# A change to a kernel

A Trainium2 kernel in raw Bass for eight cores. Each change is traced through the code before it is run; then its result is given, and at the end why.

## The inputs

From the reference program:

~~~python
kernel_name = 'mk_seq_postln_d2_jaxref_r8_5086c0'
~~~

The reference program's inputs, by name, type and shape, before any split over the cores:

~~~text
L0_attn_x: float32 [16, 256, 128]
L0_attn_log_A: float32 [128, 32]
L0_attn_B_w: float32 [32, 128]
L0_attn_B_b: float32 [32]
L0_attn_C_w: float32 [32, 128]
L0_attn_C_b: float32 [32]
L0_attn_D_skip: float32 [128]
L0_attn_dt_w: float32 [128, 128]
L0_attn_dt_b: float32 [128]
L0_ffn_w_freq_real: float32 [128, 128]
L0_ffn_w_freq_imag: float32 [128, 128]
L0_ffn_bias: float32 [128]
L1_attn_xk: float32 [4, 128, 128]
L1_attn_xv: float32 [4, 128, 128]
L1_attn_time_decay: float32 [128, 1]
L1_attn_time_first: float32 [128, 1]
L1_attn_time_mix_k: float32 [1, 1, 128]
L1_attn_time_mix_v: float32 [1, 1, 128]
L1_attn_time_mix_r: float32 [1, 1, 128]
L1_attn_Wk: float32 [128, 128]
L1_attn_Wv: float32 [128, 128]
L1_attn_Wr: float32 [128, 128]
L1_attn_Wo: float32 [128, 128]
L1_ffn_w_gate: float32 [352, 128]
L1_ffn_w_up: float32 [352, 128]
L1_ffn_w_down: float32 [128, 352]
~~~

## The kernel

This version passes the check below. Parts that the changes do not touch are left out, as marked.

~~~python
from contextlib import ExitStack
import numpy as np
import concourse.bass as bass
from concourse import mybir
F32 = mybir.dt.float32
BF16 = mybir.dt.bfloat16
I32 = mybir.dt.int32
ALU = mybir.AluOpType
ACT = mybir.ActivationFunctionType
AX = mybir.AxisListType
CORES = 8
P = 128
BATCH, SEQ = 16, 256
NSEQ = BATCH // CORES
T = NSEQ * SEQ
NT = T // P
TPS = SEQ // P
NST = 32
DL = P // NST
NG = P // DL
QD = P // 32
FF = 352
FCH = [(0, 128), (128, 128), (256, 96)]
NFT = len(FCH)
QB = 16
WGU = 2 * NFT * P
WQN = WGU + FF
LN_EPS = 1e-5
K_CLAMP, K_EPS = 60.0, 1e-8
EXP_MASK = 0x7F800000
X_STEPS = 9
LEAD = 3
HALF_DOWN = 1.0 - 2.0 ** -24
MAGIC = 1.5 * 2.0 ** 22
(V_DTB, V_BB, V_CB, V_D, V_DECAY, V_FIRST, V_MK, V_MV, V_MR, V_BIAS, V_LOGA) = range(11)
NV = V_LOGA + NG
F_DT = NV
F_ID4 = F_DT + P
F_S0 = F_ID4 + 32
F_BC = F_S0 + QD * DL
F_X = F_BC + 2 * NST
F_RED = F_X + T
F_ID = F_RED + 60
F_END = F_ID + P
F_SECOND = F_X + SEQ
(W_FR, W_FI, W_COS, W_SIN, W_NSIN, W_K, W_V, W_R, W_O, W_CEN, W_G) = range(11)
NW = W_CEN + 1
(C_LAM0, C_FIRST, C_LAM, C_EPS, C_D1, C_1MK, C_1MV, C_1MR) = range(8)
NGL = NG // QD
NF, NM = 2, 6
NB, NH = 4, 8
ITEMS = [((g, g + 1), s) for s in range(NSEQ) for g in range(0, NG, 2)]
NI = len(ITEMS)
N0 = NI // NSEQ
BATCHES = [[i, i + 1] for i in range(0, NI, 2)]
BATCH_OF = [b for b, items in enumerate(BATCHES) for _ in items]
B0 = BATCH_OF[N0 - 1] + 1
RED_LAG = 5
VEC_READS = (NI - 1,)
READ_COUNT = [sum(j not in VEC_READS for j in range(i + 1)) for i in range(NI)]
READ_COUNT_V = [sum(j in VEC_READS for j in range(i + 1)) for i in range(NI)]
DT_BANK, U_BANK = (0, 1), (2, 3, 4)
Y_BANK = (5, 6)
NU_BANK = len(U_BANK)
Z_BANK, B_BC, C_BC = 1, 7, 4
PREP_BANK = 7
UNITS = [(0, 0, TPS)] + [(1, t, 1) for t in range(TPS)]
NU = len(UNITS)
TILES_TO = [s * TPS + t0 + n for s, t0, n in UNITS]
UNIT_OF = [u for u, (_, _, n) in enumerate(UNITS) for _ in range(n)]
A_BANK, B_BANK = (7, 0, 2), (4, 1, 3)
V_BANK, V_COL = (Y_BANK[0], A_BANK[1], A_BANK[2]), (0, SEQ, SEQ)
G_BANK, UP_BANK = (7, 4, 0, 2), (5, 6, 1, 3)
def build(nc, first_in, mats, wq_in, out):
    with ExitStack() as ctx:
        def sb(name, shape, dt=F32):
            return ctx.enter_context(nc.sbuf_tensor(name, shape, dt))
        def sem(name):
            return ctx.enter_context(nc.semaphore(name))
        def sems(name, n=NU):
            return [sem(f"{name}{i}") for i in range(n)]
        first = sb("first", [P, F_END])
        vec, w_dt, id4, w_bc = first[:, 0:NV], first[:, F_DT:F_DT + P], first[:, F_ID4:F_S0], first[:, F_BC:F_X]
        id_first = first[:, F_S0:F_BC]
        xt, red, ident = first[:, F_X:F_RED], first[:, F_RED:F_ID], first[:, F_ID:F_END]
        bc_rep = sb("bc_rep", [P, 2, DL, NST])
        mat = sb("mat", [P, NW + 1, P])
        wq = sb("wq", [P, WQN])
        idle = sb("idle", [P, T], BF16)
        cst = sb("cst", [P, 8])
        asc = sb("asc", [P, NG])
        zeros = sb("zeros", [P, SEQ])
        lam_row = sb("lam_row", [P, SEQ])
        nhalf = sb("nhalf", [P, TPS])
        diag = sb("diag", [P, P])
# ... lines 96 to 104 left out
        wmix = sb("wmix", [P, 6, P])
        wgT = sb("wgT", [P, FF])
        wuT = sb("wuT", [P, FF])
        wdT = sb("wdT", [P, len(FCH), P])
        wn = sb("wn", [P, WQN])
        wp = sb("wp", [P, WQN])
# ... lines 111 to 125 left out
        def both(name, shape, dt=F32):
            return [sb(f"{name}{s}", shape, dt) for s in range(NSEQ)]
# ... lines 128 to 134 left out
        x2T = both("x2T", [P, SEQ + 1])
        kc = both("kc", [P, SEQ])
        kce = both("kce", [P, SEQ])
        kv = both("kv", [P, SEQ])
        kve = both("kve", [P, SEQ])
        sk = both("sk", [P, SEQ + 1])
# ... lines 141 to 155 left out
        def tiles(name, shape, dt=F32):
            return [sb(f"{name}{t}", shape, dt) for t in range(NT)]
# ... lines 158 to 163 left out
        hri = tiles("hri", [P, FF // QB])
        hqT = tiles("hqT", [P, len(FCH) * P])
        ss4 = tiles("ss4", [P, 1])
        ve4 = tiles("ve4", [P, 1])
        rs4 = tiles("rs4", [P, 1])
        yo = tiles("yo", [P, P])
        bank = [ctx.enter_context(nc.psum_tensor(f"bank{i}", [P, T], F32)) for i in range(8)]
# ... lines 171 to 183 left out
        red_ok = sem("batch_reduced")
        y_sb = sem("y_out"); l1_mm = sem("centred_product")
        sq1 = sem("norm1_squares"); rs1 = sem("norm1_rstd"); zc_ok = sem("fourier_rows")
        sq2 = sem("norm2_squares"); rs2 = sem("norm2_rstd"); x2_ok = sem("x2_rows")
        x2_tr = sem("x2_transposed"); x2T_ok = sem("x2_transposed_out")
        k_mm = sem("key_product"); v_mm = sem("value_product"); r_mm = sem("gate_product")
        k_min = sem("key_clamped"); kc_ok = sem("key_exp"); kce_ok = sem("key_first")
        kv_ok = sem("key_value"); kve_ok = sem("key_value_first"); sk_ok = sem("key_scan")
        skv_ok = sem("key_value_scan"); wk_ok = sem("denominator"); wkv_ok = sem("numerator")
        rec_ok = sem("denominator_inverse"); th_ok = sem("gate_tanh"); o1_ok = sem("gated_numerator")
        oT_ok = sem("time_mix"); z3_mm = sem("time_mix_rows")
        sq3 = sem("norm3_squares"); rs3 = sem("norm3_rstd"); x3_ok = sem("x3_rows")
        xq_v = sems("x_quant_vector"); xq_tr = sem("x_quant_transposed"); xqT_ok = sem("x_quant_out")
        gu_mm = sems("gate_up", NT); hg_ok = sems("silu", NT); h_v = sems("h_quant_vector", NT)
# ... lines 198 to 200 left out
        def blocks(a):
            return a.rearrange("p (b e) -> p b e", e=QB)
        def spread(s):
            return s.unsqueeze(2).to_broadcast([P, s.shape[1], QB])
        def seqs(a):
            return a.rearrange("p (s t) -> p s t", s=NSEQ)
        def tile(a, i):
            return a[:, i * P:(i + 1) * P]
        def cols(u):
            _, t0, n = UNITS[u]
            return slice(t0 * P, (t0 + n) * P)
        def tiles_of(u):
            _, t0, n = UNITS[u]
            return range(t0, t0 + n)
        def seq_cols(s):
            return slice(s * SEQ, (s + 1) * SEQ)
        def slots(a, i):
            return a[:, seq_cols(ITEMS[i][1])].unsqueeze(1).to_broadcast([P, 2, SEQ])
# ... lines 219 to 221 left out
        def _(sp):
            sp.dma_start(first[:, 0:F_SECOND], first_in[:, 0:F_SECOND]).then_inc(s_first, 16)
            sp.dma_start(first[:, F_SECOND:], first_in[:, F_SECOND:]).then_inc(s_second, 16)
            sp.dma_start(wq[:, :], wq_in).then_inc(s_wq, 16)
            sp.dma_start(mat[:, W_FR:NW, :], mats[:, W_FR:NW, :]).then_inc(s_late, 16)
            for s in range(NSEQ):
                for j, (dt_done, u_done, n) in enumerate(((hi_dt, hi_u, 1), (hi_dt, hi_u, 2), (lo_dt, lo_u, 2))):
                    sp.wait_ge(dt_done, 2 * s + n)
                    sp.wait_ge(u_done, 2 * s + n)
# ... lines 231 to 238 left out
        def _(pool):
# ... lines 240 to 252 left out
            def lowest(s):
                c = seq_cols(s)
                for k, (hi, lo) in enumerate(((hi_dt, lo_dt), (hi_u, lo_u))):
                    pool.wait_ge(hi, 2 * s + 2)
                    pool.wait_ge(lo, 2 * s + 1)
                    nc.gpsimd.tensor_tensor(part[:, k, 2, c], rest[:, k, c], part[:, k, 1, c], ALU.subtract).then_inc(lo, 1)
            lowest(0)
            pool.wait_ge(c_ok, 1)
            def second_rest():
                c = seq_cols(1)
                for k, (whole, hi, lo) in enumerate(((dtt, hi_dt, lo_dt), (uu, hi_u, lo_u))):
                    pool.wait_ge(hi, 3)
                    nc.gpsimd.tensor_tensor(rest[:, k, c], whole[:, c], part[:, k, 0, c], ALU.subtract).then_inc(lo, 1)
# ... lines 266 to 273 left out
            def read(i):
                if i == N0:
                    pool.wait_ge(c_ok, 2)
                pool.wait_ge(state_ok, i + 1)
                if i >= NH:
                    pool.wait_ge(red_ok, BATCH_OF[i - NH] + 1)
                nc.gpsimd.tensor_tensor(seqs(pp[i % NH][:, :]), seqs(hh[i % NH][:, :]), slots(crep, i),
                                        ALU.mult).then_inc(read_g, 1)
            def rsqrt(i, u, squares, done):
                s, t0, n = UNITS[u]
                w = slice(t0, t0 + n)
                pool.wait_ge(squares, TILES_TO[u])
                nc.gpsimd.tensor_scalar(ve[s][:, i, w], ss[s][:, i, w], 1.0 / P, LN_EPS, ALU.mult, ALU.add).then_inc(done, 1)
                pool.wait_ge(done, 2 * u + 1)
                nc.gpsimd.tensor_tensor(rstd[s][:, i, w], ve[s][:, i, w], nhalf[:, w], ALU.pow).then_inc(done, 1)
            def numerator(u):
                s, c = UNITS[u][0], cols(u)
                pool.wait_ge(kve_ok, u + 1)
                pool.wait_ge(skv_ok, u + 1)
                nc.gpsimd.tensor_tensor(wkv[s][:, c], kve[s][:, c], skv[s][:, c], ALU.add).then_inc(wkv_ok, 1)
            def gated(u):
                s, c = UNITS[u][0], cols(u)
                pool.wait_ge(wkv_ok, u + 1)
                pool.wait_ge(th_ok, 2 * u + 2)
                nc.gpsimd.tensor_tensor(o1[s][:, c], th[s][:, c], wkv[s][:, c], ALU.mult).then_inc(o1_ok, 1)
            def normalise_h(t):
                pool.wait_ge(h_v[t], 4)
                nc.gpsimd.tensor_tensor(blocks(hn[t][:, :]), blocks(hv[t][:, :]), spread(hri[t][:, :]),
                                        ALU.mult).then_inc(h_g[t], 1)
            def requantise_h(t):
                pool.wait_ge(h_v[t], 7)
                nc.gpsimd.tensor_tensor(hn[t][:, :], hn[t][:, :], hp[t][:, :], ALU.subtract).then_inc(h_g[t], 1)
                pool.wait_ge(h_g[t], 2)
                nc.gpsimd.tensor_tensor(blocks(hv[t][:, :]), blocks(hn[t][:, :]), spread(hsc[t][:, :]),
                                        ALU.mult).then_inc(h_g[t], 1)
            def back_on_scales(begin, end):
                c, b = slice(begin, end), slice(begin // QB, end // QB)
                pool.wait_ge(w_steps, 6)
                nc.gpsimd.tensor_tensor(wn[:, c], wn[:, c], wp[:, c], ALU.subtract).then_inc(w_pool, 1)
                pool.wait_ge(w_pool, 4 if begin else 2)
                nc.gpsimd.tensor_tensor(blocks(wq[:, c]), blocks(wn[:, c]), spread(wsc[:, b]), ALU.mult).then_inc(w_pool, 1)
            def rsqrt4(t):
                pool.wait_ge(sq4[t], 1)
                nc.gpsimd.tensor_scalar(ve4[t][:, :], ss4[t][:, :], 1.0 / P, LN_EPS, ALU.mult, ALU.add).then_inc(rs4_ok[t], 1)
                pool.wait_ge(rs4_ok[t], 1)
                nc.gpsimd.tensor_tensor(rs4[t][:, :], ve4[t][:, :], nhalf[:, 0:1], ALU.pow).then_inc(rs4_ok[t], 1)
            for i in range(NI):
                if i not in VEC_READS:
                    read(i)
                if i == 3:
                    second_dt_u()
                if i == 5:
                    second_rest()
                if i == 7:
                    lowest(1)
                if i == 10:
                    pool.wait_ge(w_steps, 3)
                    nc.gpsimd.tensor_tensor(blocks(wn[:, :]), blocks(wq[:, :]), spread(wri[:, :]), ALU.mult).then_inc(w_pool, 1)
                if i == N0 + 4:
                    rsqrt(0, 0, sq1, rs1)
                if i == N0 + 6:
                    rsqrt(1, 0, sq2, rs2)
            numerator(0)
            gated(0)
            rsqrt(0, 1, sq1, rs1)
            rsqrt(0, 2, sq1, rs1)
            rsqrt(1, 1, sq2, rs2)
            rsqrt(2, 0, sq3, rs3)
            rsqrt(1, 2, sq2, rs2)
            back_on_scales(0, WGU)
            numerator(1)
            gated(1)
            numerator(2)
            gated(2)
            rsqrt(2, 1, sq3, rs3)
            rsqrt(2, 2, sq3, rs3)
            back_on_scales(WGU, WQN)
            normalise_h(0)
            normalise_h(1)
            requantise_h(0)
            requantise_h(1)
            normalise_h(2)
            normalise_h(3)
            requantise_h(2)
            for t in range(NT):
                rsqrt4(t)
        @block.scalar
        def _(act):
            def step(ins, name):
                prepared[name] = len(prepared) + 1
                ins.then_inc(a_prep, 1)
            nc.scalar.preload_act_table_set("natural_log_exp_and_others")
# ... lines 366 to 379 left out
            def decay(i):
                act.wait_ge(dt_sp, i + 1)
                if i >= NB:
                    act.wait_ge(state_ok, i - NB + 1)
                a, dt = seqs(av[i % NB][:, :]), seqs(bank[DT_BANK[i % 2]][:, :])
                for k, g in enumerate(ITEMS[i][0]):
                    ins = nc.scalar.activation(a[:, k, 1:SEQ], dt[:, k, 1:SEQ], ACT.Exp, scale=asc[:, g:g + 1])
                ins.then_inc(decay_ok, 1)
            def split_high(s):
                c = seq_cols(s)
                act.wait_ge(dt_ok, s + 1)
                nc.scalar.activation(part[:, 0, 0, c], dtt[:, c], ACT.Copy).then_inc(hi_dt, 1)
                act.wait_ge(u_ok, s + 1)
                nc.scalar.activation(part[:, 1, 0, c], uu[:, c], ACT.Copy).then_inc(hi_u, 1)
            def split_middle(s):
                c = seq_cols(s)
                act.wait_ge(lo_dt, 2 * s + 1)
                nc.scalar.activation(part[:, 0, 1, c], rest[:, 0, c], ACT.Copy).then_inc(hi_dt, 1)
                act.wait_ge(lo_u, 2 * s + 1)
                nc.scalar.activation(part[:, 1, 1, c], rest[:, 1, c], ACT.Copy).then_inc(hi_u, 1)
            def first_c():
                act.wait_ge(c_mm, 1)
                nc.scalar.activation(crep[:, seq_cols(0)], bank[C_BC][:, 0:SEQ], ACT.Identity,
                                     bias=vec[:, V_CB:V_CB + 1]).then_inc(c_ok, 1)
            def second_b_c():
                c = seq_cols(1)
                act.wait_ge(c_mm, 2)
                nc.scalar.activation(brep[:, c], bank[PREP_BANK][:, 0:SEQ], ACT.Identity,
                                     bias=vec[:, V_BB:V_BB + 1]).then_inc(b_ok, 1)
                nc.scalar.activation(crep[:, c], bank[PREP_BANK][:, SEQ:T], ACT.Identity,
                                     bias=vec[:, V_CB:V_CB + 1]).then_inc(c_ok, 1)
# ... lines 411 to 432 left out
                    act.wait_ge(p_prep, 1)
                    step(nc.scalar.activation(pq[:, :, :], bank[PREP_BANK][:, 0:2 * P].rearrange("p (a b) -> p a b", b=P),
                                              ACT.Copy, scale=1.0 / P), 'pq')
                if g == 13:
                    act.wait_ge(p_prep, 2)
                    step(nc.scalar.activation(mfftT[:, :], bank[PREP_BANK][:, 0:P], ACT.Copy), 'mfftT')
                if g == 15:
                    act.wait_ge(p_prep, 3)
                    step(nc.scalar.activation(mfftC[:, :], bank[PREP_BANK][:, 0:P], ACT.Copy), 'mfftC')
                if g == 17:
                    act.wait_ge(p_prep, 4)
                    step(nc.scalar.activation(mat[:, W_G, :], bank[PREP_BANK][:, 0:P], ACT.Copy), 'G')
                    step(nc.scalar.activation(cb_rep[:, :], bank[PREP_BANK][:, P:2 * P], ACT.Copy), 'cb')
                    step(nc.scalar.activation(woc[:, :], bank[PREP_BANK][:, 2 * P:3 * P], ACT.Copy, scale=0.5), 'woc')
                if 9 <= g < 12:
                    i = g - 9
                    if i == 0:
                        act.wait_ge(s_late, 16)
                    step(nc.scalar.activation(wmix[:, 2 * i, :], mat[:, W_K + i, :], ACT.Copy,
                                              scale=vec[:, V_MK + i:V_MK + i + 1]), f'mix {2 * i}')
                    step(nc.scalar.activation(wmix[:, 2 * i + 1, :], mat[:, W_K + i, :], ACT.Copy,
                                              scale=cst[:, C_1MK + i:C_1MK + i + 1]), f'mix {2 * i + 1}')
            def gate_up_weights():
                for o, b, name, n in ((wgT, UP_BANK[0], 'wgT', 5), (wuT, G_BANK[0], 'wuT', 6)):
                    act.wait_ge(p_prep, n)
                    step(nc.scalar.activation(o[:, :], bank[b][:, 0:FF], ACT.Copy), name)
            def down_weights():
                act.wait_ge(p_prep, 7)
                for j, (_, n) in enumerate(FCH):
                    step(nc.scalar.activation(wdT[0:n, j, :], bank[A_BANK[1]][0:n, j * P:(j + 1) * P], ACT.Copy), f'wdT {j}')
            def y_out(u):
                s, c = UNITS[u][0], cols(u)
                act.wait_ge(red_ok, (B0, len(BATCHES))[s])
                nc.scalar.activation(yT[s][:, c], bank[Y_BANK[s]][:, c], ACT.Copy).then_inc(y_sb, 1)
            def squares(i, u, src, done):
                s = UNITS[u][0]
                for k, t in enumerate(tiles_of(u)):
                    nc.scalar.activation(squared[:, i, s, t, :], src(k, t), ACT.Square,
                                         accum_out=ss[s][:, i, t:t + 1]).then_inc(done, 1)
            def squares1(u):
                act.wait_ge(l1_mm, u + 1)
                squares(0, u, lambda k, t: bank[A_BANK[u]][:, 2 * k * P:(2 * k + 1) * P], sq1)
            def squares2(u):
                act.wait_ge(zc_ok, TILES_TO[u])
                squares(1, u, lambda k, t: zc[UNITS[u][0]][:, t, :], sq2)
            def x2_rows(u):
                s = UNITS[u][0]
                act.wait_ge(rs2, 2 * u + 2)
                for t in tiles_of(u):
                    nc.scalar.activation(x2[s][:, t, :], zc[s][:, t, :], ACT.Copy, scale=rstd[s][:, 1, t:t + 1]).then_inc(x2_ok, 1)
            def x2_out(u):
                s, c = UNITS[u][0], cols(u)
                act.wait_ge(x2_tr, u + 1)
                nc.scalar.activation(x2T[s][:, c.start + 1:c.stop + 1], bank[A_BANK[u]][:, 0:c.stop - c.start],
                                     ACT.Copy).then_inc(x2T_ok, 1)
            def key(u):
                s, c = UNITS[u][0], cols(u)
                act.wait_ge(k_min, u + 1)
                nc.scalar.activation(kc[s][:, c], kc[s][:, c], ACT.Exp).then_inc(kc_ok, 1)
                act.wait_ge(kc_ok, u + 1)
                nc.scalar.activation(kce[s][:, c], kc[s][:, c], ACT.Identity, bias=cst[:, C_EPS:C_EPS + 1],
                                     scale=cst[:, C_FIRST:C_FIRST + 1]).then_inc(kce_ok, 1)
            def gate(u):
                s, c = UNITS[u][0], cols(u)
                act.wait_ge(r_mm, u + 1)
                nc.scalar.activation(th[s][:, c], bank[B_BANK[u]][:, 0:c.stop - c.start], ACT.Tanh, scale=0.5).then_inc(th_ok, 1)
                act.wait_ge(th_ok, 2 * u + 1)
                nc.scalar.activation(th[s][:, c], th[s][:, c], ACT.Identity, bias=1.0).then_inc(th_ok, 1)
            def key_value_first(u):
                s, c = UNITS[u][0], cols(u)
                act.wait_ge(kv_ok, u + 1)
                nc.scalar.activation(kve[s][:, c], kv[s][:, c], ACT.Copy, scale=cst[:, C_FIRST:C_FIRST + 1]).then_inc(kve_ok, 1)
            def squares3(u):
                act.wait_ge(z3_mm, u + 1)
                squares(2, u, lambda k, t: tile(bank[A_BANK[u]][:, :], k), sq3)
            def x3_rows(u):
                s = UNITS[u][0]
                act.wait_ge(rs3, 2 * u + 2)
                for k, t in enumerate(tiles_of(u)):
                    nc.scalar.activation(tile(x3[s][:, :], t), tile(bank[A_BANK[u]][:, :], k), ACT.Copy,
                                         scale=rstd[s][:, 2, t:t + 1]).then_inc(x3_ok, 1)
            def xq_out(u):
                s, c = UNITS[u][0], cols(u)
                act.wait_ge(xq_tr, u + 1)
                nc.scalar.activation(xqT[s][:, c], bank[B_BANK[u]][:, SEQ:SEQ + c.stop - c.start], ACT.Copy).then_inc(xqT_ok, 1)
            def silu(t):
                act.wait_ge(gu_mm[t], 1)
                nc.scalar.activation(hg[t][:, :], bank[G_BANK[t]][:, 0:FF], ACT.Silu).then_inc(hg_ok[t], 1)
            def h_out(t):
                act.wait_ge(h_tr[t], 1)
                nc.scalar.activation(hqT[t][:, 0:2 * P], bank[UP_BANK[t]][:, 0:2 * P], ACT.Copy).then_inc(hqT_ok[t], 1)
                nc.scalar.activation(hqT[t][0:96, 2 * P:3 * P], bank[UP_BANK[t]][0:96, 2 * P:3 * P], ACT.Copy).then_inc(hqT_ok[t], 1)
            def squares4(t):
                s, i = divmod(t, TPS)
                act.wait_ge(z4_mm[t], 1)
                nc.scalar.activation(squared[:, 3, s, i, :], bank[G_BANK[t]][:, 0:P], ACT.Square,
                                     accum_out=ss4[t][:, :]).then_inc(sq4[t], 1)
            def out_rows(t):
                act.wait_ge(rs4_ok[t], 2)
                nc.scalar.activation(yo[t][:, :], bank[G_BANK[t]][:, 0:P], ACT.Copy, scale=rs4[t][:, :]).then_inc(yo_ok[t], 1)
            split_high(0)
            act.wait_ge(a_prep, prepared['A'])
            for i in range(NI):
                decay(i)
                if i == 0:
                    split_middle(0)
                    first_c()
                if i == 7:
                    split_high(1)
                if i == 9:
                    split_middle(1)
                if i == N0 - 2:
                    nc.scalar.preload_act_table_set("exp_and_others")
                prep(i)
                if i == N0 + 4:
                    y_out(0)
                if i == N0 + 5:
                    squares1(0)
                if i == N0 + 9:
                    squares2(0)
                if i == N0 + 10:
                    x2_rows(0)
            x2_out(0)
            key(0)
            key_value_first(0)
            y_out(1)
            y_out(2)
            gate(0)
            squares1(1)
            squares1(2)
            squares2(1)
            squares3(0)
            squares2(2)
            x2_rows(1)
            x3_rows(0)
            x2_out(1)
            x2_rows(2)
            x2_out(2)
            key(1)
            key_value_first(1)
            gate(1)
            key(2)
            key_value_first(2)
            gate(2)
            squares3(1)
            gate_up_weights()
            x3_rows(1)
            squares3(2)
            xq_out(0)
            x3_rows(2)
            nc.scalar.preload_act_table_set("silu_and_others")
            silu(0)
            silu(1)
            xq_out(1)
            down_weights()
            silu(2)
            xq_out(2)
            silu(3)
            h_out(0)
            h_out(1)
            squares4(0)
            squares4(1)
            h_out(2)
            h_out(3)
            out_rows(0)
# ... lines 598 to 603 left out
        def _(dve):
# ... lines 605 to 609 left out
            def positive(s):
                c = seq_cols(s)
                dve.wait_ge(sp_abs, 3 * s + 1)
                nc.vector.tensor_scalar(pos[:, c], bank[PREP_BANK if s else Z_BANK][:, 0:SEQ], vec[:, V_DTB:V_DTB + 1], 0.0,
                                        ALU.add, ALU.max).then_inc(sp_pos, 1)
            def first_b():
                c = seq_cols(0)
                dve.wait_ge(b_mm, 1)
                nc.vector.tensor_scalar(brep[:, c], bank[B_BC][:, 0:SEQ], vec[:, V_BB:V_BB + 1], None,
                                        ALU.add).then_inc(b_ok, 1)
            def first_rest(k, whole, hi, lo):
                c = seq_cols(0)
                dve.wait_ge(hi, 1)
                nc.vector.tensor_tensor(rest[:, k, c], whole[:, c], part[:, k, 0, c], ALU.subtract).then_inc(lo, 1)
            def selectors_by_part():
                dve.wait_ge(s_second, 16)
                for j in range((NM - NF) // 2):
                    nc.vector.tensor_copy(selp[:, j, :, :, :], ident.rearrange("p (q d) -> p q d", q=QD)
                                          [:, :, DL * (j + 1):DL * (j + 2)].unsqueeze(3)
                                          .to_broadcast([P, QD, DL, NST])).then_inc(selp_v, 1)
            def first_dt_u():
                c = seq_cols(0)
                dve.wait_ge(sp_pos, 1)
                dve.wait_ge(sp_abs, 3)
                nc.vector.tensor_tensor(dtt[:, c], pos[:, c], neg[:, c], ALU.add).then_inc(dt_ok, 1)
                dve.wait_ge(dt_ok, 1)
                nc.vector.tensor_tensor(uu[:, c], dtt[:, c], xt[:, c], ALU.mult).then_inc(u_ok, 1)
            def weight_scales():
                dve.wait_ge(s_wq, 16)
                nc.vector.tensor_reduce(wam[:, :], blocks(wq[:, :]), AX.X, ALU.max,
                                        apply_absolute_value=True).then_inc(w_steps, 1)
                dve.wait_ge(w_steps, 1)
                nc.vector.tensor_scalar(wsc[:, :], wam[:, :], 1.0 / 6.0, 1e-12, ALU.mult, ALU.max).then_inc(w_steps, 1)
                dve.wait_ge(w_steps, 2)
                nc.vector.reciprocal(wri[:, :], wsc[:, :]).then_inc(w_steps, 1)
# ... lines 645 to 658 left out
            def scan(i):
                dve.wait_ge(drive_ok, i + 1)
                dve.wait_ge(decay_ok, i + 1)
                if i >= NH:
                    dve.wait_ge(read_g, READ_COUNT[i - NH])
                nc.vector.tensor_tensor_scan(hh[i % NH][:, :], av[i % NB][:, :], bank[U_BANK[i % NU_BANK]][:, :], 0.0,
                                             ALU.mult, ALU.add).then_inc(state_ok, 1)
            def read(i):
                dve.wait_ge(state_ok, i + 1)
                dve.wait_ge(c_ok, 1 if i < N0 else 2)
                if i >= NH:
                    dve.wait_ge(red_ok, BATCH_OF[i - NH] + 1)
                nc.vector.tensor_tensor(seqs(pp[i % NH][:, :]), seqs(hh[i % NH][:, :]), slots(crep, i),
                                        ALU.mult).then_inc(read_v, 1)
            def rounded_weights(step):
                if step == 0:
                    dve.wait_ge(w_pool, 1)
                    nc.vector.tensor_single_scalar(wp[:, :].bitcast(I32), wn[:, :].bitcast(I32), EXP_MASK,
                                                   ALU.bitwise_and).then_inc(w_steps, 1)
                if step == 1:
                    dve.wait_ge(w_steps, 4)
                    nc.vector.tensor_scalar(wp[:, :], wp[:, :], 1.0, MAGIC, ALU.max, ALU.mult).then_inc(w_steps, 1)
                if step == 2:
                    dve.wait_ge(w_steps, 5)
                    nc.vector.scalar_tensor_tensor(wn[:, :], wn[:, :], HALF_DOWN, wp[:, :], ALU.mult,
                                                   ALU.add).then_inc(w_steps, 1)
            def fourier_rows(u):
                s = UNITS[u][0]
                dve.wait_ge(rs1, 2 * u + 2)
                for k, t in enumerate(tiles_of(u)):
                    nc.vector.scalar_tensor_tensor(zc[s][:, t, :], bank[A_BANK[u]][:, (2 * k + 1) * P:(2 * k + 2) * P],
                                                   rstd[s][:, 0, t:t + 1], cb_rep[:, :], ALU.mult, ALU.add).then_inc(zc_ok, 1)
            def clamp(u):
                s, c = UNITS[u][0], cols(u)
                dve.wait_ge(k_mm, u + 1)
                nc.vector.tensor_scalar(kc[s][:, c], bank[A_BANK[u]][:, 0:c.stop - c.start], K_CLAMP, None,
                                        ALU.min).then_inc(k_min, 1)
            def decayed_sum(u, total, values, done):
                s, c = UNITS[u][0], cols(u)
                start = 0.0
                if c.start:
                    dve.wait_ge(done, u)
                    start = total[s][:, c.start:c.start + 1]
                nc.vector.tensor_tensor_scan(total[s][:, c.start + 1:c.stop + 1], lam_row[:, c], values[s][:, c], start,
                                             ALU.mult, ALU.add).then_inc(done, 1)
            def key_scan(u):
                dve.wait_ge(kc_ok, u + 1)
                decayed_sum(u, sk, kc, sk_ok)
            def key_value(u):
                s, c = UNITS[u][0], cols(u)
                dve.wait_ge(kc_ok, u + 1)
                dve.wait_ge(v_mm, u + 1)
                nc.vector.tensor_tensor(kv[s][:, c], kc[s][:, c], bank[V_BANK[u]][:, V_COL[u]:V_COL[u] + c.stop - c.start],
                                        ALU.mult).then_inc(kv_ok, 1)
            def key_value_scan(u):
                dve.wait_ge(kv_ok, u + 1)
                decayed_sum(u, skv, kv, skv_ok)
            def denominator(u):
                s, c = UNITS[u][0], cols(u)
                dve.wait_ge(kce_ok, u + 1)
                dve.wait_ge(sk_ok, u + 1)
                nc.vector.tensor_tensor(wk[s][:, c], kce[s][:, c], sk[s][:, c], ALU.add).then_inc(wk_ok, 1)
            def inverse(u):
                s, c = UNITS[u][0], cols(u)
                dve.wait_ge(wk_ok, u + 1)
                nc.vector.reciprocal(rec[s][:, c], wk[s][:, c]).then_inc(rec_ok, 1)
            def time_mix(u):
                s, c = UNITS[u][0], cols(u)
                dve.wait_ge(rec_ok, u + 1)
                dve.wait_ge(o1_ok, u + 1)
                nc.vector.tensor_tensor(oT[s][:, c], o1[s][:, c], rec[s][:, c], ALU.mult).then_inc(oT_ok, 1)
            def quantise_x(u, begin, end):
                s, c = UNITS[u][0], cols(u)
                b = slice(c.start // QB, c.stop // QB)
                for step in range(begin, end):
                    if step == 0:
                        dve.wait_ge(x3_ok, TILES_TO[u])
                    else:
                        dve.wait_ge(xq_v[u], step)
                    if step == 0:
                        ins = nc.vector.tensor_reduce(xam[s][:, b], blocks(x3[s][:, c]), AX.X, ALU.max,
                                                      apply_absolute_value=True)
                    if step == 1:
                        ins = nc.vector.tensor_scalar(xsc[s][:, b], xam[s][:, b], 1.0 / 6.0, 1e-12, ALU.mult, ALU.max)
                    if step == 2:
                        ins = nc.vector.reciprocal(xri[s][:, b], xsc[s][:, b])
                    if step == 3:
                        ins = nc.vector.tensor_tensor(blocks(xn[s][:, c]), blocks(x3[s][:, c]), spread(xri[s][:, b]), ALU.mult)
                    if step == 4:
                        ins = nc.vector.tensor_single_scalar(xp[s][:, c].bitcast(I32), xn[s][:, c].bitcast(I32), EXP_MASK,
                                                             ALU.bitwise_and)
                    if step == 5:
                        ins = nc.vector.tensor_scalar(xp[s][:, c], xp[s][:, c], 1.0, MAGIC, ALU.max, ALU.mult)
                    if step == 6:
                        ins = nc.vector.scalar_tensor_tensor(xn[s][:, c], xn[s][:, c], HALF_DOWN, xp[s][:, c], ALU.mult, ALU.add)
                    if step == 7:
                        ins = nc.vector.tensor_tensor(xn[s][:, c], xn[s][:, c], xp[s][:, c], ALU.subtract)
                    if step == 8:
                        ins = nc.vector.tensor_tensor(blocks(xq[s][:, c]), blocks(xn[s][:, c]), spread(xsc[s][:, b]), ALU.mult)
                    ins.then_inc(xq_v[u], 1)
            def hidden(t, begin, end):
                for step in range(begin, end):
                    if step == 0:
                        dve.wait_ge(hg_ok[t], 1)
                        ins = nc.vector.tensor_tensor(hv[t][:, :], hg[t][:, :], bank[UP_BANK[t]][:, 0:FF], ALU.mult)
                    else:
                        dve.wait_ge(h_v[t], step)
# ... lines 766 to 785 left out
                    ins.then_inc(h_v[t], 1)
            def regrid_h(t):
                dve.wait_ge(h_v[t], 7)
                nc.vector.tensor_tensor(hn[t][:, :], hn[t][:, :], hp[t][:, :], ALU.subtract).then_inc(h_g[t], 1)
            def rescale_h(t):
                dve.wait_ge(h_g[t], 2)
                nc.vector.tensor_tensor(blocks(hv[t][:, :]), blocks(hn[t][:, :]), spread(hsc[t][:, :]),
                                        ALU.mult).then_inc(h_g[t], 1)
            dve.wait_ge(g_prep, 2 + 3 * NSEQ + NB)
            drive(0)
            scan(0)
            drive(1)
            for i in range(1, NI):
                if i + 1 < NI:
                    drive(i + 1)
                scan(i)
                if i - 1 in VEC_READS:
                    read(i - 1)
                if i == 3:
                    positive(1)
                if i == 5:
                    weight_scales()
                if i == NI - 1:
                    clamp(0)
                    if i in VEC_READS:
                        read(i)
                if i == N0 + 6:
                    fourier_rows(0)
            key_scan(0)
            key_value(0)
            denominator(0)
            key_value_scan(0)
            inverse(0)
            rounded_weights(0)
            time_mix(0)
            fourier_rows(1)
            rounded_weights(1)
            fourier_rows(2)
            rounded_weights(2)
            quantise_x(0, 0, 4)
            clamp(1)
            quantise_x(0, 4, 6)
            key_scan(1)
            key_value(1)
            denominator(1)
            clamp(2)
            key_value_scan(1)
            inverse(1)
            key_value(2)
            key_scan(2)
            key_value_scan(2)
            denominator(2)
            time_mix(1)
            inverse(2)
            time_mix(2)
            quantise_x(0, 6, X_STEPS)
            for step in range(X_STEPS + LEAD):
                if step < X_STEPS:
                    quantise_x(1, step, step + 1)
                else:
                    hidden(0, step - X_STEPS, step - X_STEPS + 1)
                if step >= LEAD:
                    quantise_x(2, step - LEAD, step - LEAD + 1)
            hidden(0, LEAD, 4)
            hidden(1, 0, 4)
            round_h(0, 0, 3)
            round_h(1, 0, 3)
            hidden(2, 0, 4)
            hidden(3, 0, 4)
            round_h(2, 0, 3)
            round_h(3, 0, 3)
            regrid_h(3)
            rescale_h(3)
        @block.tensor
        def _(pe):
            def mm(o, lhsT, rhs, start=True, stop=True, **kw):
                return nc.tensor.matmul(o, lhsT, rhs, start=start, stop=stop, **kw)
            pe.wait_ge(idle_ok, 1)
            for _ in range(14):
                mm(bank[Y_BANK[0]][:, 0:SEQ], idle[:, 0:P], idle[:, 0:SEQ])
            pe.wait_ge(s_first, 16)
            mm(bank[Z_BANK][:, 0:SEQ], w_dt, xt[:, seq_cols(0)]).then_inc(z_mm, 1)
# ... lines 868 to 871 left out
            for _ in range(2):
                mm(bank[Y_BANK[0]][:, :], idle[:, 0:P], idle[:, :])
            def spread_to(o, i, src, each, stacked):
                groups, s = ITEMS[i]
                c = seq_cols(s)
                for k, g in enumerate(groups):
                    gl, q = divmod(g, QD)
                    to = o[:, k * SEQ:(k + 1) * SEQ]
# ... lines 880 to 913 left out
            def skip():
                pe.wait_ge(a_prep, prepared['diag'])
                pe.wait_ge(s_second, 16)
                for s in range(NSEQ):
                    mm(bank[Y_BANK[s]][:, 0:SEQ], diag[:, :], xt[:, s * SEQ:(s + 1) * SEQ], True, False,
                       skip_group_check=True)
            def reduce_batch(b):
                last = BATCHES[b][-1]
                if b == 0:
                    pe.wait_ge(s_second, 16)
                pe.wait_ge(read_g, READ_COUNT[last])
                if READ_COUNT_V[last]:
                    pe.wait_ge(read_v, READ_COUNT_V[last])
                for i in BATCHES[b]:
                    groups, s = ITEMS[i]
                    for k, g in enumerate(groups):
                        gl, q = divmod(g, QD)
                        ins = mm(bank[Y_BANK[s]][32 * q:32 * q + 32, 0:SEQ], red[:, 28 - 4 * gl:60 - 4 * gl],
                                 pp[i % NH][:, k * SEQ:(k + 1) * SEQ], False, gl == NGL - 1, skip_group_check=True)
                ins.then_inc(red_ok, 1)
            def second_dt():
                pe.wait_ge(s_second, 16)
                pe.wait_ge(b_ok, 1)
                mm(bank[PREP_BANK][:, 0:SEQ], w_dt, xt[:, seq_cols(1)]).then_inc(z_mm, 1)
            def second_b_c():
                pe.wait_ge(sp_abs, 4)
                pe.wait_ge(sp_pos, 2)
                mm(bank[PREP_BANK][:, 0:SEQ], w_b, xt[:, seq_cols(1)]).then_inc(b_mm, 1)
                mm(bank[PREP_BANK][:, SEQ:T], w_c, xt[:, seq_cols(1)]).then_inc(c_mm, 1)
            def weights(o, parts, by=ident):
                for at, n, src, m in parts:
                    ins = mm(o[0:n, at:at + m], src, by[0:m, 0:m])
                ins.then_inc(p_prep, 1)
# ... lines 947 to 951 left out
                    second_b_c()
                if g == 10:
                    pe.wait_ge(s_late, 16)
                    pe.wait_ge(c_ok, 2)
                    mm(o[:, 0:P], mat[:, W_FR, :], mat[:, W_COS, :], True, False)
                    mm(o[:, 0:P], mat[:, W_FI, :], mat[:, W_SIN, :], False, True)
                    mm(o[:, P:2 * P], mat[:, W_FI, :], mat[:, W_COS, :], True, False)
                    mm(o[:, P:2 * P], mat[:, W_FR, :], mat[:, W_NSIN, :], False, True).then_inc(p_prep, 1)
                if g == 12:
                    pe.wait_ge(a_prep, prepared['pq'])
                    mm(o[:, 0:P], mat[:, W_COS, :], pq[:, 0, :], True, False)
                    mm(o[:, 0:P], mat[:, W_NSIN, :], pq[:, 1, :], False, False)
                    mm(o[:, 0:P], ident, ident, False, True).then_inc(p_prep, 1)
                if g == 14:
                    pe.wait_ge(a_prep, prepared['mfftT'])
                    mm(o[:, 0:P], mfftT[:, :], mat[:, W_CEN, :]).then_inc(p_prep, 1)
                if g == 16:
                    pe.wait_ge(a_prep, prepared['mfftC'])
                    mm(o[:, 0:P], mat[:, W_CEN, :], mfftC[:, :])
                    mm(o[:, P:2 * P], biasb[:, :], mat[:, W_CEN, :])
                    mm(o[:, 2 * P:3 * P], mat[:, W_O, :], mat[:, W_CEN, :]).then_inc(p_prep, 1)
            def gate_up_transposes():
                pe.wait_ge(w_pool, 3)
                pe.wait_ge(x3_ok, TILES_TO[0])
                weights(bank[UP_BANK[0]], [(f, P, wq[0:n, j * P:(j + 1) * P], n) for j, (f, n) in enumerate(FCH)])
                weights(bank[G_BANK[0]], [(f, P, wq[0:n, (NFT + j) * P:(NFT + j + 1) * P], n) for j, (f, n) in enumerate(FCH)])
            def down_transposes():
                pe.wait_ge(w_pool, 5)
                pe.wait_ge(x3_ok, TILES_TO[1])
                weights(bank[A_BANK[1]], [(j * P, n, wq[:, WGU + f:WGU + f + n], P) for j, (f, n) in enumerate(FCH)],
                        mat[:, W_CEN, :])
            def centred(u):
                s = UNITS[u][0]
                pe.wait_ge(y_sb, u + 1)
                if u == 0:
                    pe.wait_ge(a_prep, prepared['woc'])
                for k, t in enumerate(tiles_of(u)):
                    ins = mm(bank[A_BANK[u]][:, 2 * k * P:(2 * k + 2) * P], tile(yT[s][:, :], t),
                             mat[:, W_CEN:W_G + 1, :].rearrange("p a d -> p (a d)"))
                ins.then_inc(l1_mm, 1)
            def x2_transpose(u):
                s = UNITS[u][0]
                pe.wait_ge(x2_ok, TILES_TO[u])
                for k, t in enumerate(tiles_of(u)):
                    ins = nc.tensor.transpose(tile(bank[A_BANK[u]][:, :], k), x2[s][:, t, :], ident)
                ins.then_inc(x2_tr, 1)
            def product(i, o, u, done):
                s, c = UNITS[u][0], cols(u)
                mm(o, wmix[:, 2 * i, :], x2T[s][:, c.start + 1:c.stop + 1], True, False)
                mm(o, wmix[:, 2 * i + 1, :], x2T[s][:, c], False, True).then_inc(done, 1)
            def value_product(u):
                c = cols(u)
                pe.wait_ge(x2T_ok, u + 1)
                product(1, bank[V_BANK[u]][:, V_COL[u]:V_COL[u] + c.stop - c.start], u, v_mm)
            def key_product(u):
                c = cols(u)
                pe.wait_ge(x2T_ok, u + 1)
                product(0, bank[A_BANK[u]][:, 0:c.stop - c.start], u, k_mm)
            def gate_product(u):
                c = cols(u)
                product(2, bank[B_BANK[u]][:, 0:c.stop - c.start], u, r_mm)
            def keep_warm(n, b):
                for _ in range(n):
                    mm(bank[b][:, :], idle[:, 0:P], idle[:, :])
            def time_mix_rows(u):
                s = UNITS[u][0]
                pe.wait_ge(kv_ok, u + 1)
                for k, t in enumerate(tiles_of(u)):
                    o = tile(bank[A_BANK[u]][:, :], k)
                    mm(o, x2T[s][:, 1 + t * P:1 + (t + 1) * P], mat[:, W_CEN, :], True, False)
                    if k == 0:
                        pe.wait_ge(oT_ok, u + 1)
                    ins = mm(o, tile(oT[s][:, :], t), woc[:, :], False, True)
                ins.then_inc(z3_mm, 1)
            def xq_transpose(u):
                s = UNITS[u][0]
                pe.wait_ge(xq_v[u], X_STEPS)
                for k, t in enumerate(tiles_of(u)):
                    ins = nc.tensor.transpose(bank[B_BANK[u]][:, SEQ + k * P:SEQ + (k + 1) * P], tile(xq[s][:, :], t), ident)
                ins.then_inc(xq_tr, 1)
            def gate_up(t):
                s, i = divmod(t, TPS)
                pe.wait_ge(xqT_ok, UNIT_OF[t] + 1)
                pe.wait_ge(a_prep, prepared['wuT'] if t < TPS else len(prepared))
                mm(bank[G_BANK[t]][:, 0:FF], tile(xqT[s][:, :], i), wgT[:, :])
                mm(bank[UP_BANK[t]][:, 0:FF], tile(xqT[s][:, :], i), wuT[:, :]).then_inc(gu_mm[t], 1)
            def h_transpose(t):
                pe.wait_ge(h_g[t], 3)
                for j, (f, n) in enumerate(FCH):
                    ins = nc.tensor.transpose(bank[UP_BANK[t]][0:n, j * P:(j + 1) * P], hv[t][:, f:f + n], ident)
                ins.then_inc(h_tr[t], 1)
            def down(t):
                s, i = divmod(t, TPS)
                o = bank[G_BANK[t]][:, 0:P]
                pe.wait_ge(hg_ok[t], 1)
                mm(o, ident, tile(x3[s][:, :], i), True, False)
                pe.wait_ge(hqT_ok[t], 2)
                for j, (f, n) in enumerate(FCH):
                    ins = mm(o, hqT[t][0:n, j * P:(j + 1) * P], wdT[0:n, j, :], False, j == len(FCH) - 1)
                ins.then_inc(z4_mm[t], 1)
            summed = 0
            for i in range(NI):
                spread_item(i)
                if i == 3:
                    skip()
                prep(i)
                while summed < len(BATCHES) and BATCHES[summed][-1] + RED_LAG <= i:
                    reduce_batch(summed)
                    summed += 1
                if i == N0 + 5:
                    pe.wait_ge(a_prep, prepared['woc'])
                    centred(0)
            x2_transpose(0)
            key_product(0)
            value_product(0)
            for b in range(summed, len(BATCHES)):
                reduce_batch(b)
            gate_product(0)
            centred(1)
            centred(2)
            keep_warm(4, Y_BANK[1])
            time_mix_rows(0)
            keep_warm(5, Y_BANK[1])
            x2_transpose(1)
            keep_warm(1, Y_BANK[1])
            value_product(1)
            key_product(1)
            x2_transpose(2)
            gate_product(1)
            value_product(2)
            key_product(2)
            gate_product(2)
            gate_up_transposes()
            keep_warm(3, Y_BANK[1])
            time_mix_rows(1)
            time_mix_rows(2)
            xq_transpose(0)
            gate_up(0)
            gate_up(1)
            xq_transpose(1)
            down_transposes()
            gate_up(2)
            xq_transpose(2)
            gate_up(3)
            pe.wait_ge(h_v[0], 1)
            keep_warm(6, UP_BANK[0])
            h_transpose(0)
            pe.wait_ge(h_v[1], 1)
            keep_warm(5, UP_BANK[1])
            h_transpose(1)
            down(0)
            down(1)
            keep_warm(5, UP_BANK[0])
            h_transpose(2)
            keep_warm(2, UP_BANK[0])
            h_transpose(3)
            down(2)
            down(3)
def constants():
# ... lines 1111 to 1117 left out
    id4 = np.tile(np.eye(32, dtype=np.float32), (QD, 1))
# ... lines 1119 to 1121 left out
def layout(v):
# ... lines 1123 to 1125 left out
    rep = lambda n: np.tile(a(n).reshape(-1, 1), (DL, 1))
# ... lines 1127 to 1133 left out
    mats = np.stack([slots[i] for i in range(NW)], axis=1)
    wq = np.zeros((P, WQN), np.float32)
    for i, n in enumerate(("L1_ffn_w_gate", "L1_ffn_w_up")):
        for j, (f, m) in enumerate(FCH):
            wq[0:m, (i * NFT + j) * P:(i * NFT + j + 1) * P] = a(n)[f:f + m]
    wq[:, WGU:] = a("L1_ffn_w_down")
    head = np.concatenate([vecs, a("L0_attn_dt_w").T, id4,
                           ident.reshape(P, QD, P // QD)[:, :, 0:DL].reshape(P, QD * DL), a("L0_attn_B_w").T, a("L0_attn_C_w").T], axis=1)
    return {"mats": mats, "wq": wq}, head, np.concatenate([red, ident], axis=1)
def kernel(**inputs):
    import concourse.bacc as bacc
# ... lines 1145 to 1150 left out
    ins = {n: nc.dram_tensor(n, v.shape, mybir.dt.from_np(v.dtype), kind="ExternalInput").ap() for n, v in maps[0].items()}
    out = nc.dram_tensor("out_rows", (T, P), F32, kind="ExternalOutput").ap()
# ... lines 1153 to 1156 left out
~~~

## The check

Each version is built for the chip and then run in the instruction-level simulator with its race detector on. The run must end, and the outputs must be finite and agree with the reference within bounds. A version can fail by a data race, a semaphore race, a deadlock, NaN or inf, wrong values, a read of memory that it has not written, or a refusal by the build. The simulator fills memory that was never written with NaN and refuses most reads of bytes that still belong to an earlier tile.

## Change 1, to the kernel above

~~~diff
--- before.py
+++ after.py
@@ -52,7 +52,7 @@
 ITEMS = [((g, g + 1), s) for s in range(NSEQ) for g in range(0, NG, 2)]
 NI = len(ITEMS)
 N0 = NI // NSEQ
-BATCHES = [[i, i + 1] for i in range(0, NI, 2)]
+BATCHES = [[i, i + 1] for i in range(0, NI - 2, 2)] + [[NI - 2], [NI - 1]]
 BATCH_OF = [b for b, items in enumerate(BATCHES) for _ in items]
 B0 = BATCH_OF[N0 - 1] + 1
 RED_LAG = 5
@@ -69,7 +69,7 @@
 TILES_TO = [s * TPS + t0 + n for s, t0, n in UNITS]
 UNIT_OF = [u for u, (_, _, n) in enumerate(UNITS) for _ in range(n)]
 A_BANK, B_BANK = (7, 0, 2), (4, 1, 3)
-V_BANK, V_COL = (Y_BANK[0], A_BANK[1], A_BANK[2]), (0, SEQ, SEQ)
+V_BANK, WARM_BANK = (Y_BANK[0], Y_BANK[1], Y_BANK[0]), 1
 G_BANK, UP_BANK = (7, 4, 0, 2), (5, 6, 1, 3)
 def build(nc, first_in, mats, wq_in, out):
     with ExitStack() as ctx:
@@ -333,13 +333,13 @@
                     rsqrt(0, 0, sq1, rs1)
                 if i == N0 + 6:
                     rsqrt(1, 0, sq2, rs2)
-            numerator(0)
-            gated(0)
             rsqrt(0, 1, sq1, rs1)
             rsqrt(0, 2, sq1, rs1)
+            numerator(0)
             rsqrt(1, 1, sq2, rs2)
+            gated(0)
+            rsqrt(1, 2, sq2, rs2)
             rsqrt(2, 0, sq3, rs3)
-            rsqrt(1, 2, sq2, rs2)
             back_on_scales(0, WGU)
             numerator(1)
             gated(1)
@@ -553,24 +553,24 @@
                 if i == N0 + 10:
                     x2_rows(0)
             x2_out(0)
-            key(0)
-            key_value_first(0)
             y_out(1)
             y_out(2)
-            gate(0)
+            key(0)
             squares1(1)
             squares1(2)
+            key_value_first(0)
+            gate(0)
             squares2(1)
-            squares3(0)
             squares2(2)
             x2_rows(1)
-            x3_rows(0)
             x2_out(1)
             x2_rows(2)
             x2_out(2)
             key(1)
+            squares3(0)
             key_value_first(1)
             gate(1)
+            x3_rows(0)
             key(2)
             key_value_first(2)
             gate(2)
@@ -708,7 +708,7 @@
                 s, c = UNITS[u][0], cols(u)
                 dve.wait_ge(kc_ok, u + 1)
                 dve.wait_ge(v_mm, u + 1)
-                nc.vector.tensor_tensor(kv[s][:, c], kc[s][:, c], bank[V_BANK[u]][:, V_COL[u]:V_COL[u] + c.stop - c.start],
+                nc.vector.tensor_tensor(kv[s][:, c], kc[s][:, c], bank[V_BANK[u]][:, 0:c.stop - c.start],
                                         ALU.mult).then_inc(kv_ok, 1)
             def key_value_scan(u):
                 dve.wait_ge(kv_ok, u + 1)
@@ -806,25 +806,23 @@
                 if i == 5:
                     weight_scales()
                 if i == NI - 1:
-                    clamp(0)
                     if i in VEC_READS:
                         read(i)
+                    clamp(0)
                 if i == N0 + 6:
                     fourier_rows(0)
+            rounded_weights(0)
+            rounded_weights(1)
             key_scan(0)
             key_value(0)
             denominator(0)
             key_value_scan(0)
+            fourier_rows(1)
+            fourier_rows(2)
             inverse(0)
-            rounded_weights(0)
+            rounded_weights(2)
             time_mix(0)
-            fourier_rows(1)
-            rounded_weights(1)
-            fourier_rows(2)
-            rounded_weights(2)
-            quantise_x(0, 0, 4)
             clamp(1)
-            quantise_x(0, 4, 6)
             key_scan(1)
             key_value(1)
             denominator(1)
@@ -837,8 +835,9 @@
             denominator(2)
             time_mix(1)
             inverse(2)
+            quantise_x(0, 0, 4)
             time_mix(2)
-            quantise_x(0, 6, X_STEPS)
+            quantise_x(0, 4, X_STEPS)
             for step in range(X_STEPS + LEAD):
                 if step < X_STEPS:
                     quantise_x(1, step, step + 1)
@@ -1002,7 +1001,11 @@
             def value_product(u):
                 c = cols(u)
                 pe.wait_ge(x2T_ok, u + 1)
-                product(1, bank[V_BANK[u]][:, V_COL[u]:V_COL[u] + c.stop - c.start], u, v_mm)
+                if u == 1:
+                    pe.wait_ge(y_sb, NU)
+                if u == 2:
+                    pe.wait_ge(kv_ok, 1)
+                product(1, bank[V_BANK[u]][:, 0:c.stop - c.start], u, v_mm)
             def key_product(u):
                 c = cols(u)
                 pe.wait_ge(x2T_ok, u + 1)
@@ -1064,25 +1067,25 @@
             x2_transpose(0)
             key_product(0)
             value_product(0)
-            for b in range(summed, len(BATCHES)):
+            for b in range(summed, len(BATCHES) - 1):
                 reduce_batch(b)
             gate_product(0)
+            reduce_batch(len(BATCHES) - 1)
             centred(1)
             centred(2)
-            keep_warm(4, Y_BANK[1])
-            time_mix_rows(0)
-            keep_warm(5, Y_BANK[1])
+            keep_warm(10, WARM_BANK)
             x2_transpose(1)
-            keep_warm(1, Y_BANK[1])
+            key_product(1)
             value_product(1)
-            key_product(1)
             x2_transpose(2)
+            key_product(2)
             gate_product(1)
             value_product(2)
-            key_product(2)
+            time_mix_rows(0)
             gate_product(2)
             gate_up_transposes()
-            keep_warm(3, Y_BANK[1])
+            pe.wait_ge(kv_ok, 2)
+            keep_warm(3, V_BANK[1])
             time_mix_rows(1)
             time_mix_rows(2)
             xq_transpose(0)
~~~

### Trace

1. Hunks in order.
 - `BATCHES`: the final pair is split into `[NI - 2], [NI - 1]`. Touches `BATCH_OF`, `B0` and the `red_ok` targets.
 - `V_BANK`: now (5, 6, 5), all at column 0. `V_COL` goes and `WARM_BANK = 1` arrives.
 - Pool: tail order of `rsqrt`, `numerator(0)`, `gated(0)`.
 - Scalar: tail order of `key(0)`, `gate(0)`, `squares3(0)`, `x3_rows(0)`.
 - Vector: `key_value` operand; `clamp(0)` now follows `read(i)`; tail order of `rounded_weights`, `fourier_rows`, `quantise_x(0, ...)`.
 - Tensor: two new waits in `value_product`; the last batch comes after `gate_product(0)`; warm matmuls go to bank 1; `time_mix_rows(0)` comes after `value_product(2)`; a new `kv_ok` 2 wait, then warm matmuls into bank 6.

2. Batch arithmetic. DL=4, NG=32, NI=32, N0=16. There are 15 pairs plus [30] and [31], so 17 batches. `BATCH_OF[15]` is 7 and `B0` is 8 as before. `y_out(1)` asks for `red_ok` 17. In the main loop the last trip, i=31, admits batches whose last item is at most 26, that is up to batch 12 = [24, 25], so `summed` is 13. After the loop come 13, 14, 15, then 16: 17 increments in all. Batch 15 waits `read_g` 31 and no `read_v`. Batch 16 waits `read_g` 31 and `read_v` 1. `pp` reuse at i=31 asks for `BATCH_OF[23] + 1` = 12, which the loop reaches at i=28. The counts agree.

3. Does `gate_product(0)` before batch 16 overwrite bank 4 too early? Bank 4 is `U_BANK[2]`, last used by item 29 (29 % 3 = 2). Batch 15 waits `read_g` 31; Pool's `read(30)` waits `state_ok` 31, so scans 29 and 30 are finished. Item 31 uses bank 3. No overlap there.

4. Does the `read(31)`/`clamp(0)` swap or the last batch block anything? `read(31)` needs `state_ok` 32, `c_ok` 2 and `red_ok` 12, none of them from after the PE loop. `clamp(0)` needs `k_mm` 1, and `key_product(0)` sits ahead of the batches. `y_out(1)` gets `red_ok` 17 after `read_v` 1. Then `key(0)` follows on ScalarE. No cycle.

5. Warm matmuls in bank 1 write all 512 columns. The latest earlier readers are the odd items' decays on ScalarE. `centred(2)` waits `y_sb` 3, and `y_out(2)` is behind `decay(31)` on a queue that the Trainium skill's PSUM page calls strict FIFO. The next user, `gate_product(1)`, is also PE, and matmuls complete in program order. Clean.

6. Middle-section cycles. Pool: `rsqrt(0, 1)` needs `squares1(1)` (from `centred(1)`, `y_sb` 2). `numerator(0)` needs `skv_ok` 1, which DVE issues before `fourier_rows(1)`. `rsqrt(1, 1)` needs `squares2(1)`, hence `zc_ok` 3 from `fourier_rows(1)`, hence `rs1` 4, already earlier on Pool. `gated(0)` needs `th_ok` 2 from `gate(0)`, ahead of `squares2(1)`. `time_mix(0)` then runs and `clamp(1)` follows. `rsqrt(1, 2)` needs `sq2` 4 from `squares2(2)`, hence `zc_ok` 4 from `fourier_rows(2)`, which is before `time_mix(0)`. `key_product(2)` needs `x2T_ok` 3; `time_mix_rows(0)` needs `oT_ok` 1; `squares3(0)` follows `key(1)`, whose `k_min` 2 comes from `clamp(1)`. Everything drains up to `x3_rows(0)`.

7. Bank 6, unit 1. `value_product(1)` waits `y_sb` 3, so both reads of `bank[Y_BANK[1]]` are over. The warm matmuls into bank 6 come after `pe.wait_ge(kv_ok, 2)`, so `key_value(1)` has read its product. Ordered.

8. Bank 5, unit 2, write side. `value_product(2)` writes `bank[5][:, 0:128]` after `pe.wait_ge(kv_ok, 1)`, so unit 0's product has been read. Ordered.

9. Bank 5, unit 2, read side. `key_value(2)` reads `bank[V_BANK[2]][:, 0:128]` on DVE. Who writes bank 5 next? `gate_up_transposes`: `weights(bank[UP_BANK[0]], ...)` with `UP_BANK[0]` = 5 and chunks at columns 0, 128, 256, so columns 0:352 on all partitions. Is that held until `kv_ok` 3?
 PE's sequence after the product is `time_mix_rows(0)` (waits `kv_ok` 1 and `oT_ok` 1), `gate_product(2)` (no wait), then `pe.wait_ge(w_pool, 3)` and `pe.wait_ge(x3_ok, TILES_TO[0])` = 2. The `kv_ok` 2 wait comes after the transposes and would be one short anyway; `kv_ok` 3 is first asked for in `time_mix_rows(2)`.

10. Do those two waits carry `kv_ok` 3 indirectly? `x3_ok` 2 comes from `x3_rows(0)`. ScalarE's order is `key(1)`, `squares3(0)`, `key_value_first(1)` (which waits `kv_ok` 2), `gate(1)`, `x3_rows(0)`, `key(2)`. So it carries `kv_ok` 2 only. Worse, `key_value(2)` waits `kc_ok` 3, which `key(2)` supplies after `x3_rows(0)`. So the read cannot start until after the `x3_ok` 2 increment, one of the two that release the transposes.
 `w_pool` 3 comes from `back_on_scales(0, WGU)`, which waits `w_steps` 6 (`rounded_weights(2)`, before `time_mix(0)` on DVE) and stands before `numerator(1)`. Pool's preceding `rsqrt(2, 0)` waits `sq3` 2, from `squares3(0)`. Nothing there depends on `key_value(2)`.
 Before the change unit 2's product lay in bank 2 from column 256, outside bank 5; the move brought this conflict.

11. Could timing hide it? `back_on_scales` makes two passes over 768 columns on Pool, so on some schedules DVE reads first and the numbers survive. That is a duration, not an order: no semaphore joins the read to the write, and the skill's PSUM page also makes a PE write beside a DVE read in one bank and quadrant a collision. The check runs a race detector, so the unordered pair counts by itself.

12. Remaining places. `quantise_x(0, 0, 4)` after `inverse(2)` still waits `x3_ok` 2. `rounded_weights(2)` moving earlier only needs its own steps and `w_pool` 1. `time_mix_rows(0)` overwrites bank 7 after `kv_ok` 1, which follows `clamp(0)` on DVE. The partly omitted `prep`, `drive` and `spread_item` do not sit in the tail where the fault lies.

13. Weighing. No deadlock appears ahead of the fault, and the counts and operands are legal. The one fault is the PE transposes into bank 5 columns 0:352 against DVE's `key_value(2)` read of columns 0:128, unordered on every path. Wrong values would be the consequence if the write lands first; the race itself stands in either case. The forecast is a data race on bank 5.

Verdict before the run: it fails with a data race (chance of passing: 5 in 100).

### Result

The version failed with a data race.

~~~text
PsumBankConflict: PSUM bank conflict (core 0): PE WRITE(bank5) and the earlier DVE READ(bank5) both use PSUM bank 5, partitions 0-31, and nothing orders them: the earlier instruction is DVE instruction #102 and engine PE is only synchronized with DVE instructions through #97.
Prior Instruction I-920 : DVE TensorTensor wait:S[value_product]>=3 out=[dt.float32@kv1_set+128:[[256, 128], [1, 128]]] in=[dt.float32@kc1_set+128:[[256, 128], [1, 128]], dt.float32@bank5_set:[[512, 128], [1, 128]]] op=AluOpType.mult  update:S[key_value]++1
Current Instruction I-1479 :  PE Matmult wait:S[x3_rows]>=2 out=[dt.float32@bank5_set:[[512, 128], [1, 128]]] in=[dt.float32@first_set+854:[[982, 128], [1, 128]], dt.float32@wq_set:[[1120, 128], [1, 128]]] start_tensor_calc=True stop_tensor_calc=True tile_size=(128, 128) tile_position=(0, 0) 
~~~

## Trying a fix

Steps 9 and 10 found this: DVE #102 is `key_value(2)`, reading `bank5` after `value_product` 3; I-1479 is the first `gate_up_transposes` matmul, released by `x3_rows` 2, with DVE known only through #97. The repair here supplies `kv_ok` 3 before the transposes; this also covers bank 6.

~~~diff
--- before.py
+++ after.py
@@ -1084,6 +1084,6 @@
             time_mix_rows(0)
             gate_product(2)
+            pe.wait_ge(kv_ok, 3)
             gate_up_transposes()
-            pe.wait_ge(kv_ok, 2)
             keep_warm(3, V_BANK[1])
             time_mix_rows(1)
~~~

`kv_ok` 3 orders the bank 5 read before the transposes, and the bank 6 read before the warm matmuls. The new risk is a cycle: `key_value(2)` needs `key(2)`, `clamp(2)` and unit 2's products. Their PE work, with `time_mix_rows(0)` and `gate_product(1)`, precedes the new wait, and ScalarE reaches `key(2)` before `gate_up_weights`. So no deadlock is expected. The other bank handovers look ordered; a fault hidden behind the first remains possible. Chance of passing: 90 in 100.

The patched version passed the check.

The run confirms that waiting for `kv_ok` 3 before `gate_up_transposes()` removes the conflict without a deadlock; the patched version was not run on a chip. The patch cures the fault. It gives up the overlap of both transpose groups with `key_value(2)`, though the group into bank 7 did not need that wait. The layout and the new queue orders of the change stay, and the printed lines show no other place to mend.

## Why change 1 failed

The next writer of a bank must be ordered after the read that the change moved there, by a wait on its count or through other waits that carry it; of this pair the message says "nothing orders them". By the Trainium skill's PSUM page, a PE write during a DVE read of one bank and quadrant collides, and the read mostly gets wrong data; a read after the write finds weights (neither was run on a chip).

The trace in hindsight. The trace's forecast was right. Steps 9 and 10 decided it, and they hold. The message shows the DVE read as the earlier instruction, as step 11 allowed. Step 12 set aside the partly omitted `prep`, `drive` and `spread_item` as outside the tail, and the named pair lies in printed lines. The patched version passed, so the check found no second fault behind the first.

To carry over. When a product moves to another PSUM bank, find the next writer of that bank and check that its waits carry the moved read's own count, here `kv_ok` 3, not the count of an earlier unit.
